# A change to a kernel

A Trainium2 kernel in raw Bass. Each change is traced through the code before it is run; then its result is given, and at the end why.

## The inputs

The reference program's inputs, by name, type and shape:

~~~text
L0_attn_x: float32 [8, 256, 128]
L0_attn_wq: float32 [128, 128]
L0_attn_wk: float32 [128, 128]
L0_attn_wv: float32 [128, 128]
L0_attn_wgq: float32 [128, 64]
L0_attn_wgk: float32 [128, 64]
L0_attn_wgv: float32 [128, 64]
L0_attn_r_out_w: float32 [64, 128]
L0_attn_gate_local_w: float32 [16, 8]
L0_attn_gate_remote_w: float32 [16, 8]
L0_attn_w_out: float32 [128, 128]
L0_ffn_Wg: float32 [128, 8]
L0_ffn_bg: float32 [8]
L0_ffn_W1: float32 [8, 128, 512]
L0_ffn_b1: float32 [8, 512]
L0_ffn_W2: float32 [8, 512, 128]
L0_ffn_b2: float32 [8, 128]
L0_c: float32 [8, 128]
L0_wmod: float32 [128, 768]
L1_attn_Wq: float32 [128, 128]
L1_attn_Wk: float32 [128, 128]
L1_attn_Wv: float32 [128, 128]
L1_attn_Wo: float32 [128, 128]
L1_ffn_w_gate: float32 [352, 128]
L1_ffn_w_up: float32 [352, 128]
L1_ffn_w_down: float32 [128, 352]
L1_c: float32 [8, 128]
L1_wmod: float32 [128, 768]
~~~

## The kernel

This version passes the check below. Parts that the changes do not touch are left out, as marked.

~~~python
from contextlib import ExitStack
import concourse.bass as bass
from concourse import mybir
ALU = mybir.AluOpType
ACT = mybir.ActivationFunctionType
BF16 = mybir.dt.bfloat16
F32 = mybir.dt.float32
I32 = mybir.dt.int32
F32R = mybir.dt.float32r
AX = mybir.AxisListType.X
P = 128
C = 128
B = 8
T = 2
# ... lines 15 to 18 left out
E = 8
HC = 4
FH = 352
FCH = [(0, 128), (128, 128), (256, 96)]
NEG = -1e30
PAD = 64
K_ID = 0
# ... lines 26 to 34 left out
K_END = K_TRI + 64
MODT = [(0, 0), (0, 1), (0, 3), (0, 4), (1, 0), (1, 1)]
def wait(eng, sem, value):
    if isinstance(value, int) and value <= 0:
        return
    eng.wait_ge(sem, value)
# ... lines 41 to 43 left out
    def __init__(self, eng, sem, start=0):
        self.eng, self.sem, self.n, self.it, self.per = eng, sem, start, None, 0
# ... lines 46 to 57 left out
def has(b, lo, hi):
    return not isinstance(b, int) or lo <= b < hi
# ... lines 60 to 67 left out
        for par in range(2):
# ... lines 69 to 78 left out
        last = nc.vector.bn_stats(stats[:, t, :], m["x"][:, t, :])
# ... lines 80 to 83 left out
        last = nc.vector.bn_aggr(mv[:, t, :], stats[:, t, :])
    last.then_inc(m["s_first_mv"], 1)
def first_rstd(nc, pool, m, i):
# ... lines 87 to 92 left out
    nc.gpsimd.tensor_tensor(rstd[:], veps[:, 0:T], m["mhalf"][:, 0:T], ALU.pow).then_inc(m["s_first_pool"], 1)
# ... lines 94 to 100 left out
def setup(nc, io, m, loads):
    with ExitStack() as ctx:
        def sb(name, shape, dt=F32):
            return ctx.enter_context(nc.sbuf_tensor(name, shape, dt))
        def sem(name):
            return ctx.enter_context(nc.semaphore(name))
        c_sb = sb("c_sb", [B, 2, C])
        c_exp = sb("c_exp", [B, 2, C])
        c_sig = sb("c_sig", [B, 2, C])
        c_silu = sb("c_silu", [B, 2, C])
        cT = sb("cT", [P, 2, B])
        wmod = [sb(f"wmod{i}", [P, 6 * C]) for i in range(2)]
        mod8 = sb("mod8", [B, 2, 6 * C])
        gsgn = sb("gsgn", [B, 2, 2, C])
        gabs = sb("gabs", [B, 2, 2, C])
# ... lines 116 to 127 stand in the diff
        @block.sync
        def _(sp):
            sp.dma_start(c_sb[:, 0, :], io["L0_c"]).then_inc(s_c, 16)
            sp.dma_start(c_sb[:, 1, :], io["L1_c"]).then_inc(s_c, 16)
            sp.dma_start(con[:], io["constants"]).then_inc(s_con, 16)
            sp.dma_start(wmod[0][:], io["L0_wmod"]).then_inc(s_wm, 16)
            sp.dma_start(wmod[1][:], io["L1_wmod"]).then_inc(s_wm, 16)
            sp.dma_start(m["x"][:], io["L0_attn_x"].rearrange("b (t p) f -> p (b t) f", p=P)).then_inc(loads["x"], 16)
# ... lines 136 to 153 stand in the diff
            act.dma_start(gcol[:, 0:1], io["L0_attn_gate_local_w"].rearrange("h (d a) -> (h d) a", a=1)).then_inc(s_wq, 16)
            act.dma_start(gcol[:, 1:2], io["L0_attn_gate_remote_w"].rearrange("h (d a) -> (h d) a", a=1)).then_inc(s_wq, 16)
            act.wait_ge(s_c, 32)
            nc.scalar.activation(c_exp[:], c_sb[:], ACT.Exp, scale=-1.0).then_inc(s_exp, 1)
            act.dma_start(m["wgq"][:], io["L0_attn_wgq"]).then_inc(s_w0, 16)
            act.dma_start(m["wgk"][:], io["L0_attn_wgk"]).then_inc(s_w0, 16)
            act.dma_start(m["wgv"][:], io["L0_attn_wgv"]).then_inc(s_w0, 16)
            act.dma_start(m["rout"][:], io["L0_attn_r_out_w"]).then_inc(s_w0, 16)
            act.dma_start(m["wo0"][:], io["L0_attn_w_out"]).then_inc(s_w0, 16)
# ... lines 163 to 169 stand in the diff
            act.wait_ge(s_w0, 16 * 7)
        @block.gpsimd
        def _(pool):
            link = Chain(pool, s_pool)
            nc.gpsimd.memset(m["hT"][:], 0.0)
            nc.gpsimd.memset(m["mhalf"][:], -0.5)
# ... lines 176 to 182 stand in the diff
                    last = nc.gpsimd.memset(m["GV"][k][64 * r:64 * r + 64, :, 9 * r + 8:9 * r + 9], 1.0)
                link(last)
            first_rstd(nc, pool, m, 0)
        @block.vector
        def _(dve):
            link = Chain(dve, s_chain)
            dve.wait_ge(s_exp, 1)
            link(nc.vector.tensor_scalar_add(c_sig[:], c_exp[:], 1.0))
            link(nc.vector.reciprocal(c_exp[:], c_sig[:]))
            nc.vector.tensor_tensor(c_silu[:], c_sb[:], c_exp[:], ALU.mult).then_inc(s_dve, 1)
            dve.wait_ge(s_pe, 1)
            nc.vector.tensor_copy(cT[:], ps[4][:, 0:2 * B].rearrange("p (l b) -> p l b", l=2)).then_inc(s_dve, 1)
            dve.wait_ge(s_wq, 16 * 3)
            dve.wait_ge(s_con, 16)
            for i in range(2):
                nc.vector.tensor_scalar(G[:, i, :], con[:, K_H:K_H + H], gcol[:, i:i + 1], None, ALU.mult)
            dve.wait_ge(s_pe, 2)
            nc.vector.tensor_copy(wqT0[:], ps[7][:, 0:128]).then_inc(s_dve, 1)
# ... lines 201 to 204 left out
            dve.wait_ge(s_pe, 3)
# ... lines 206 to 214 left out
            nc.vector.tensor_scalar_add(mod8[:, 1, 4 * C:5 * C], mod8[:, 1, 4 * C:5 * C], 1.0).then_inc(s_dve, 1)
            dve.wait_ge(loads["x"], 16)
            first_stats(nc, dve, m, 0)
            dve.wait_ge(s_pe, 4)
            for i, j in MODT:
# ... lines 220 to 232 stand in the diff
            pe.wait_ge(s_con, 16)
            pe.wait_ge(s_dve, 1)
            for i in range(2):
                last = nc.tensor.transpose(ps[4][:, B * i:B * i + B], c_silu[:, i, :], con[0:B, 0:B])
            last.then_inc(s_pe, 1)
            pe.wait_ge(s_wq, 16 * 3)
            nc.tensor.transpose(ps[7][:, 0:128], m["wq0"][:], ident).then_inc(s_pe, 1)
            pe.wait_ge(s_dve, 2)
            pe.wait_ge(s_wm, 32)
            for i in range(2):
                for j in range(2):
                    last = nc.tensor.matmul(ps[2 * i + j][0:B, 0:384], cT[:, i, :], wmod[i][:, 384 * j:384 * j + 384],
                                            start=True, stop=True)
            last.then_inc(s_pe, 1)
            for i, j in MODT:
                last = nc.tensor.matmul(ps[5][:, 48 * i + B * j:48 * i + B * j + B], wmod[i][:, C * j:C * j + C], cT[:, i, :],
                                        start=True, stop=True)
# ... lines 250 to 260 stand in the diff
    J = P // W
    KW = 2 * W
# ... lines 263 to 267 left out
    JOBS = ([(0, "V1", 0), (0, "T", 1), (1, "K", 1), (1, "RT", -1), (2, "Q0", 1), (2, "R", -1), (3, "Q1", 1), (3, "GA", 1),
# ... lines 269 to 272 left out
    with ExitStack() as ctx:
        def sb(name, shape, dt=F32):
            return ctx.enter_context(nc.sbuf_tensor(f"a{layer}_{name}", shape, dt))
        def pb(name):
            return ctx.enter_context(nc.psum_tensor(f"a{layer}_{name}", [P, 512], F32))
        def sem(name):
            return ctx.enter_context(nc.semaphore(f"a{layer}_{name}"))
# ... lines 280 to 311 left out
        hT, GV, con, identb, modT, x = (m[k] for k in ["hT", "GV", "con", "identb", "modT", "x"])
# ... lines 313 to 316 left out
        ident = con[:, K_ID:K_ID + 128]
        bankS = [pb("S0"), pb("S1")]
        bankT = [pb("T0"), pb("T1")]
# ... lines 320 to 322 left out
        filled = {name: sem(f"{name}_filled") for name in NAMES}
        read = {name: sem(f"{name}_read") for name in NAMES}
        s_scores, s_shift, s_prob, s_tr, s_pT, s_pv, s_oev = [sem(n) for n in [
            "scores_ready", "shifted", "probs_ready", "probs_transposed", "pT_ready", "pv_done", "O_read"]]
        NOE = NU if L0 else T
        s_mv, s_rstd, s_xn, s_pool4, s_rem, s_comb, s_x, s_loc, s_h2, s_coef = [sem(n) for n in [
# ... lines 329 to 335 stand in the diff
            away = (k - lag) // NU
            return NU * b + (k - lag), b + away, (k - lag) % NU, away
        def kind(u):
            return u % NT == 1, (u % NT) // 2
        @block.gpsimd
        def _(pool):
# ... lines 342 to 349 left out
                link(nc.gpsimd.tensor_tensor(rstd[:], veps[:], m["mhalf"][:, 0:T], ALU.pow))
# ... lines 351 to 407 left out
        def _(dve):
# ... lines 409 to 449 left out
            def read_o(n, b, u):
# ... lines 451 to 462 left out
                if lat:
# ... lines 464 to 466 left out
                    nc.vector.tensor_tensor(rem[:, t, :].rearrange("p (h d) -> p h d", d=HD), o[:, :, 0:8],
                                            recl[:].unsqueeze(2).to_broadcast([P, LATH, HD]), ALU.mult).then_inc(s_oev, 1)
# ... lines 469 to 489 left out
            def scale_remote(b):
# ... lines 491 to 493 left out
                nc.vector.tensor_tensor(remote[:].rearrange("p t (h d) -> p t h d", d=HD),
                                        bank_of["R"][:, 0:256].rearrange("p (t h d) -> p t h d", t=T, d=HD),
                                        coef[:, 1].unsqueeze(3).to_broadcast([P, T, H, HD]), ALU.mult).then_inc(read["R"], 1)
            def gate_y(b):
                dve.wait_ge(filled["Y"], b + 1)
                wait(dve, s_x, b)
                nc.vector.tensor_tensor(yg[:], bank_of["Y"][:, 0:256].rearrange("p (t c) -> p t c", t=T),
# ... lines 501 to 507 stand in the diff
                if has(ub, 0, B):
                    softmax_shift(n, u, (NU * par + u) % 4)
                if L0 and k == 3 and has(b - 1, 0, B):
                    scale_remote(b - 1)
                n3, ub3, u3, _ = near(b, k, 3)
# ... lines 513 to 518 left out
                    read_o(n3, ub3, u3)
                if k == 2 and has(b - 1, 0, B):
# ... lines 521 to 526 stand in the diff
            def prologue():
                stats_of(1)
            run(dve, NU, slot, prologue, [link])
        @block.scalar
        def _(act):
# ... lines 532 to 569 left out
            def slot(b, k, par):
# ... lines 571 to 574 left out
                n1, ub1, u1, _ = near(b, k, 1)
# ... lines 576 to 579 left out
                if has(b, 0, B):
                    n, _, u, _ = near(b, k, 0)
# ... lines 582 to 591 left out
        def _(pe):
            def bank_free(b, i):
                if not isinstance(b, int):
                    q = (i - 2) % len(JOBS)
                    _, name, db = JOBS[q]
                    pe.wait_ge(read[name], b + db + (1 if q < i else 0))
                    return
                for q in range(i % 2, len(JOBS), 2):
                    _, name, db = JOBS[q]
# ... lines 601 to 639 left out
                        last = nc.tensor.matmul(bank[:, 256 + 32 * t:288 + 32 * t], hT[:, PAD + P * t:PAD + P * t + P], m["WG"][:],
                                                start=True, stop=True)
# ... lines 642 to 696 left out
            def values(n, b, u, par):
# ... lines 698 to 716 left out
                        out, rhs = bankO[t][:, 18 * h:18 * h + 18], V[par][:, 2 * t:2 * t + 2, h, :]
                    last = nc.tensor.matmul(out, lhsT, rhs, start=True, stop=True)
# ... lines 719 to 724 stand in the diff
                nn, ubn, un, awayn = near(b, k, -1)
                if has(ubn, 0, B):
                    scores(nn, ubn, un, (par + awayn) % 2)
                n2, ub2, u2, away2 = near(b, k, 2)
                for step in range(2):
                    for i, name, jb in todo[step:step + 1]:
# ... lines 731 to 736 left out
def build(nc, io, out):
    with ExitStack() as ctx:
        def sb(name, shape, dt=F32):
            return ctx.enter_context(nc.sbuf_tensor(name, shape, dt))
        m = {
            "con": sb("con", [P, K_END]), "identb": sb("identb", [P, P], BF16), "maskb": sb("maskb", [P, K_Q0 - K_LOC0], BF16),
            "x": sb("x", [P, B * T, C]), "modT": sb("modT", [P, 2, 6, B]),
            "gates0": sb("gates0", [P, B, 2 * C]), "rows1": sb("rows1", [P, B, 4 * C]),
            "wq0": sb("wq0", [P, C]), "wk0": sb("wk0", [P, C]), "wv0": sb("wv0", [P, C]), "wo0": sb("wo0", [P, C]),
# ... lines 746 to 758 stand in the diff
        for name in ["s_first_stats", "s_first_mv", "s_first_pool", "s_first_rstd"]:
            m[name] = ctx.enter_context(nc.semaphore(name))
# ... lines 761 to 767 stand in the diff
        attention(nc, m, 1)
        quant_ffn(nc, m, loads, out)
PRODUCTS = [(0, 1), (1, 0), (0, 0)]
def experts(nc, io, m, loads):
    with ExitStack() as ctx:
        def sb(name, shape, dt=F32):
            return ctx.enter_context(nc.sbuf_tensor(f"e_{name}", shape, dt))
        def pb(name):
            return ctx.enter_context(nc.psum_tensor(f"e_{name}", [P, 512], F32))
        def sem(name):
            return ctx.enter_context(nc.semaphore(f"e_{name}"))
        stats, mv, veps, rstd = sb("stats", [P, T, 6]), sb("mv", [P, T, 2]), sb("veps", [P, T]), sb("rstd", [P, T])
        xn = sb("xn", [P, T, C])
        hTe = [sb(f"hT{k}", [P, T * P]) for k in range(2)]
# ... lines 782 to 789 left out
        top, lg, ex, tot = sb("top", [P, T]), sb("lg", [P, T, E]), sb("ex", [P, T, E]), sb("tot", [P, T])
# ... lines 791 to 793 left out
        bankF = pb("F")
        x, con, modT = m["x"], m["con"], m["modT"]
        ident = con[:, K_ID:K_ID + 128]
        s_hid, s_gelu, s_y, s_acc, s_ff, s_fe, s_mv, s_rstd, s_xn, s_lg, s_ex, s_sel, s_x, s_dch, s_pch = [sem(n) for n in [
            "hidden_ready", "gelu_done", "y_ready", "accumulated", "front_filled", "front_read", "stats_ready", "rstd_ready",
            "xn_ready", "logits_ready", "exp_ready", "weights_ready", "x_updated", "dve_chain", "pool_chain"]]
        s_hTs, s_w1h, s_w1s = [sem(n) for n in ["features_split", "w1_high", "w1_split"]]
        NF = 4
        fronts = [(1, "T"), (2, "G"), (5, "ST"), (6, "B2")]
        job = {name: i for i, (_, name) in enumerate(fronts)}
        block = ctx.enter_context(nc.Block())
        @block.sync
        def _(sp):
            for i, n in enumerate(["w_gate", "w_up"]):
                sp.dma_start(m["wraw1"][:, i, 0:2, :], io["L1_ffn_" + n][0:256, :].rearrange("(k p) f -> p k f", p=P)).then_inc(loads["q"], 16)
                sp.dma_start(m["wraw1"][0:96, i, 2, :], io["L1_ffn_" + n][256:FH, :]).then_inc(loads["q"], 16)
            sp.dma_start(m["wraw2"][:], io["L1_ffn_w_down"]).then_inc(loads["q"], 16)
        @block.gpsimd
        def _(pool):
            link = Chain(pool, s_pch)
            link.per_pair = 4
            def rstd_of(b):
                pool.wait_ge(s_mv, b)
                settle(pool)
                link(nc.gpsimd.tensor_scalar_add(veps[:], mv[:, :, 1], 1e-5))
                nc.gpsimd.tensor_tensor(rstd[:], veps[:], m["mhalf"][:, 0:T], ALU.pow).then_inc(s_rstd, 1)
            def update(b, par):
                pool.wait_ge(s_acc, E * (b + 1))
                wait(pool, s_x, b)
                link(nc.gpsimd.tensor_tensor(yg[:], acc[par][:], m["gates0"][:, b, C:2 * C].unsqueeze(1).to_broadcast([P, T, C]),
                                             ALU.mult))
                xt = x[:, bass.ds(T * b, T), :]
                nc.gpsimd.tensor_tensor(xt, xt, yg[:], ALU.add).then_inc(s_x, 1)
            def slot(b, k, par):
                if k == 0 and has(b, 1, B + 1):
                    update(b - 1, 1 - par)
                if k == 7 and has(b, -1, B - 2):
                    rstd_of(b + 2)
# ... lines 832 to 844 stand in the diff
                for t in range(T):
                    last = nc.vector.bn_stats(stats[:, t, :], x[:, T * b + t, :])
# ... lines 847 to 851 left out
            def normalise(b):
                dve.wait_ge(s_rstd, b)
                wait(dve, s_ff, NF * (b - 1) + 1)
                for t in range(T):
                    last = nc.vector.tensor_scalar(xn[:, t, :], x[:, T * b + t, :], mv[:, t, 0:1], rstd[:, t:t + 1],
                                                   ALU.subtract, ALU.mult)
# ... lines 858 to 866 stand in the diff
                link(nc.vector.reciprocal(tot[:], tot[:]))
                link(nc.vector.tensor_tensor(prb[:], ex[:], tot[:].unsqueeze(2).to_broadcast([P, T, E]), ALU.mult))
                other = prb[:].unsqueeze(2).to_broadcast([P, T, E, E])
                own = prb[:].unsqueeze(3).to_broadcast([P, T, E, E])
# ... lines 871 to 881 left out
                nc.vector.tensor_tensor(sel[par][:], prb[:], tot[:].unsqueeze(2).to_broadcast([P, T, E]), ALU.mult).then_inc(s_sel, 1)
            def accumulate(n, b, e, par):
                dve.wait_ge(s_y, n + 1)
                if e == 0:
                    dve.wait_ge(s_fe, NF * (b + 1))
# ... lines 887 to 893 left out
            def split_features(b, par):
                dve.wait_ge(s_fe, NF * b + 1)
                wait(dve, s_hid, HC * E * (b - 1))
                link(nc.vector.tensor_copy(hTs[par][0][:], hTe[par][:]))
                nc.vector.tensor_tensor(hTs[par][1][:], hTe[par][:], hTs[par][0][:].bitcast(F32), ALU.subtract).then_inc(s_hTs, 1)
            def split_weights(e):
                dve.wait_ge(s_w1h, e + 1)
                nc.vector.tensor_tensor(w1s[1][:, e], m["w1"][:, e], w1s[0][:, e].bitcast(F32), ALU.subtract).then_inc(s_w1s, 1)
            def slot(b, k, par):
# ... lines 903 to 917 left out
                if isinstance(b, int) and b == B - 2:
                    if k == 0:
                        dve.wait_ge(loads["q"], 16 * 5)
                    m["qw1"].step(k, 0, chain_w1, m["wraw1"][:].rearrange("p a k (g j) -> p (a k g) j", j=16))
                    m["qw2"].step(k, 0, chain_w2, m["wraw2"][:].rearrange("p (g j) -> p g j", j=16))
                if isinstance(b, int) and b == B - 1 and k == 0:
                    m["qw1"].rescale(dve, nc.vector, 0, m["wq"][:])
                    m["qw2"].rescale(dve, nc.vector, 0, m["wdq"][:])
                if isinstance(b, int) and b == B - 1 and k == 2:
# ... lines 927 to 932 stand in the diff
                logits(0)
                select(0, 0)
                stats_of(1)
            run(dve, E, slot, prologue, [link], 0, 1)
        @block.scalar
        def _(act):
            def feed_h(b, par):
                act.wait_ge(s_ff, NF * b + 1)
                nc.scalar.activation(hTe[par][:], bankF[:, 0:T * P], ACT.Identity,
                                     bias=modT[:, 0, 3, bass.ds(b, 1)], scale=modT[:, 0, 4, bass.ds(b, 1)]).then_inc(s_fe, 1)
            def gelu(n, e, par):
                wait(act, s_y, n - 1)
                for c in range(HC):
                    act.wait_ge(s_hid, HC * n + c + 1)
                    nc.scalar.activation(hid[e % 2][:, c, :], bankH[c][:, 0:T * P], ACT.Gelu_apprx_tanh,
                                         bias=m["b1T"][:, HC * e + c:HC * e + c + 1]).then_inc(s_gelu, 1)
            def high_weights(e):
                nc.scalar.copy(w1s[0][:, e], m["w1"][:, e]).then_inc(s_w1h, 1)
            def fronts_of(b, k, par):
                if k == 1:
                    feed_h(b, par)
                if k == 3:
                    act.wait_ge(s_fe, NF * b + job["G"] + 1)
                    wait(act, s_sel, b)
                    nc.scalar.activation(ex[:], lg[:], ACT.Exp).then_inc(s_ex, 1)
                if k == 5:
                    act.wait_ge(s_ff, NF * b + job["ST"] + 1)
                    nc.scalar.copy(selT[:], bankF[0:E, 0:T * P]).then_inc(s_fe, 1)
                if k == 6:
                    act.wait_ge(s_ff, NF * b + job["B2"] + 1)
                    wait(act, s_acc, E * (b - 1) + 1)
                    nc.scalar.copy(b2s[:], bankF[:, 0:T * C].rearrange("p (t c) -> p t c", t=T)).then_inc(s_fe, 1)
            def slot(b, k, par):
                e, nb = (k + 1) % E, b + (k + 1) // E
                if isinstance(b, int) and b == 0 and k < E - 3:
# ... lines 968 to 973 stand in the diff
                    first_norm(nc, act, m, 2)
            def prologue():
                act.wait_ge(loads["ffn"], 16 * 5)
                for e in range(2):
                    high_weights(e)
                for k in (1, 3):
# ... lines 980 to 987 stand in the diff
            def front(b, par, name):
                i = job[name]
                wait(pe, s_fe, NF * b + i)
                if name == "T":
                    first = isinstance(b, int) and b == 0
                    if not first:
                        pe.wait_ge(s_xn, b)
                    for t in range(T):
# ... lines 996 to 1004 stand in the diff
                    for t in range(T):
                        last = nc.tensor.transpose(bankF[0:E, P * t:P * t + P], sel[par][:, t, :], ident)
                else:
                    for t in range(T):
                        last = nc.tensor.matmul(bankF[:, C * t:C * t + C], selT[:, P * t:P * t + P], m["b2"][:], start=True, stop=True)
                last.then_inc(s_ff, 1)
            def hidden(n, e, par):
                for c in range(HC):
                    wait(pe, s_gelu, HC * (n - 1) + c + 1)
# ... lines 1014 to 1017 left out
            def output(n, e):
                pe.wait_ge(s_gelu, HC * (n + 1))
# ... lines 1020 to 1025 left out
            def slot(b, k, par):
                e, db = (k + 1) % E, (k + 1) // E
                if has(b + db, 0, B):
                    if db:
                        pe.wait_ge(s_hTs, b + 2)
                    if isinstance(b, int) and b == 0 and k < E - 1:
                        pe.wait_ge(s_w1s, e + 1)
# ... lines 1033 to 1038 stand in the diff
                            front(b + 1, 1 - par, name)
            def prologue():
                pe.wait_ge(loads["ffn"], 16 * 5)
                for _, name in fronts[0:2]:
                    front(0, 0, name)
# ... lines 1044 to 1051 stand in the diff
ROUND = 1.5 * 2.0 ** 22
class Chain2:
    def __init__(self, eng, sem, per_pair):
        self.eng, self.sem, self.n, self.it, self.per, self.per_pair = eng, sem, 0, None, 0, per_pair
    def mark(self, ins):
        ins.then_inc(self.sem, 1)
        self.n += 1
    def meet(self):
        self.eng.wait_ge(self.sem, self.n if self.it is None else self.it * self.per + self.n)
    enter, leave = Chain.enter, Chain.leave
class Quantiser:
    STEPS = 7
    def __init__(self, nc, ctx, name, n):
        def sb(s, shape):
            return ctx.enter_context(nc.sbuf_tensor(f"{name}_{s}", shape, F32))
# ... lines 1067 to 1069 left out
        self.scaled, self.rounded, self.done, self.chain = (ctx.enter_context(nc.semaphore(f"{name}_{s}"))
                                                            for s in ("scaled", "rounded", "quantised", "chain"))
    def step(self, k, i, chain, src3):
        v = self.nc.vector
        blocks = [P, self.n // 16, 16]
        if k > 0:
            chain.meet()
        if k == 0:
            wait(chain.eng, self.done, i)
            chain.mark(v.tensor_reduce(self.sc[:], src3, AX, ALU.max, apply_absolute_value=True))
        elif k == 1:
            chain.mark(v.tensor_scalar(self.sc[:], self.sc[:], 1.0 / 6.0, 1e-12, ALU.mult, ALU.max))
        elif k == 2:
            chain.mark(v.reciprocal(self.rs[:], self.sc[:]))
        elif k == 3:
            v.scalar_tensor_tensor(self.v[:].rearrange("p (g k) -> p g k", k=16), src3, TIE,
                                   self.rs[:].unsqueeze(2).to_broadcast(blocks), ALU.mult, ALU.mult).then_inc(self.scaled, 1)
        elif k == 4:
            chain.eng.wait_ge(self.scaled, i + 1)
            chain.mark(v.tensor_scalar(self.mag[:].bitcast(I32), self.v[:].bitcast(I32), EXPONENT, None, ALU.bitwise_and))
        elif k == 5:
            chain.mark(v.tensor_scalar(self.mag[:], self.mag[:], 1.0, ROUND, ALU.max, ALU.mult))
        elif k == 6:
            chain.mark(v.tensor_tensor(self.sum[:], self.v[:], self.mag[:], ALU.add))
        else:
            v.tensor_tensor(self.grid[:], self.sum[:], self.mag[:], ALU.subtract).then_inc(self.rounded, 1)
    def rescale(self, eng, v, i, out):
        eng.wait_ge(self.rounded, i + 1)
        v.tensor_tensor(out.rearrange("p (g k) -> p g k", k=16), self.grid[:].rearrange("p (g k) -> p g k", k=16),
                        self.sc[:].unsqueeze(2).to_broadcast([P, self.n // 16, 16]), ALU.mult).then_inc(self.done, 1)
def quant_ffn(nc, m, loads, out):
    with ExitStack() as ctx:
        def sb(name, shape, dt=F32):
            return ctx.enter_context(nc.sbuf_tensor(f"q_{name}", shape, dt))
        def sem(name):
            return ctx.enter_context(nc.semaphore(f"q_{name}"))
# ... lines 1106 to 1108 left out
        hq, hqT = sb("hq", [P, T * C]), sb("hqT", [P, T, P])
# ... lines 1110 to 1119 left out
        qx = Quantiser(nc, ctx, "qx", T * C)
        qu = Quantiser(nc, ctx, "qu", T * FH)
        x, con, rows = m["x"], m["con"], m["rows1"]
        ident = con[:, K_ID:K_ID + 128]
        (s_wT, s_wTe, s_xT, s_xTe, s_gu, s_sg, s_u, s_uT, s_uTe, s_y, s_yg, s_x, s_mv, s_rstd, s_xn, s_h, s_out, s_dch,
         s_pch) = [sem(n) for n in ["w_transposed", "w_ready", "x_transposed", "xT_ready", "gate_up_ready", "silu_ready", "u_ready",
                                    "u_transposed", "uT_ready", "y_ready", "yg_ready", "x_updated", "stats_ready", "rstd_ready",
                                    "xn_ready", "h_ready", "stored", "dve_chain", "pool_chain"]]
        block = ctx.enter_context(nc.Block())
        @block.sync
        def _(sp):
            for b in range(B):
                sp.wait_ge(s_x, b + 2)
                sp.dma_start(out[b].rearrange("(t p) f -> p t f", p=P), x[:, T * b:T * b + T, :]).then_inc(s_out, 16)
            sp.wait_ge(s_out, 16 * B)
        @block.gpsimd
        def _(pool):
            link = Chain(pool, s_pch)
            link.per_pair = 2 * 3
            def rstd_of(b):
                pool.wait_ge(s_mv, b)
                wait(pool, s_xn, b - 1)
                settle(pool)
                nc.gpsimd.tensor_scalar_mul(negmean[:], mv[:, :, 0], -1.0)
                link(nc.gpsimd.tensor_scalar_add(veps[:], mv[:, :, 1], 1e-5))
                link(nc.gpsimd.tensor_tensor(rstd[:], veps[:], m["mhalf"][:, 0:T], ALU.pow))
                nc.gpsimd.tensor_tensor(shift[:], rstd[:], negmean[:], ALU.mult).then_inc(s_rstd, 1)
            def modulate(b):
                first = isinstance(b, int) and b == 0
                if not first:
                    pool.wait_ge(s_xn, b)
                link(nc.gpsimd.tensor_tensor(xm[:], (m["first_xn"] if first else xn)[:], rows[:, b, 2 * C:3 * C].unsqueeze(1).to_broadcast([P, T, C]), ALU.mult))
# ... lines 1152 to 1162 stand in the diff
                if has(b, 1, B + 1):
                    pool.wait_ge(s_yg, b)
                    xt = x[:, bass.ds(T * (b - 1), T), :]
                    nc.gpsimd.tensor_tensor(xt, xt, yg[:], ALU.add).then_inc(s_x, 1)
            def prologue():
                nc.gpsimd.memset(yg[:], 0.0).then_inc(s_x, 1)
                for b in range(3):
# ... lines 1170 to 1175 stand in the diff
            link = Chain(dve, s_dch)
            link.per_pair = 2
            chain_x = Chain2(dve, qx.chain, 2 * 6)
            chain_u = Chain2(dve, qu.chain, 2 * 6)
            h3 = h[:].rearrange("p t (g k) -> p (t g) k", k=16)
# ... lines 1181 to 1188 left out
                    last = nc.vector.bn_aggr(mv[:, t, :], stats[:, t, :])
                last.then_inc(s_mv, 1)
# ... lines 1191 to 1201 stand in the diff
                    dve.wait_ge(s_sg, b + 1)
                    wait(dve, qu.scaled, b)
                    nc.vector.tensor_tensor(u[:].rearrange("p (t f) -> p t f", t=T), guv[:, :, 1, 0:FH], sg[:], ALU.mult)\
# ... lines 1205 to 1214 stand in the diff
                if has(b, 1, B + 1):
                    dve.wait_ge(s_y, b)
                    dve.wait_ge(s_x, b)
                    nc.vector.tensor_tensor(yg[:], bankY[:, 0:T * C].rearrange("p (t c) -> p t c", t=T),
                                            rows[:, b - 1, 3 * C:4 * C].unsqueeze(1).to_broadcast([P, T, C]), ALU.mult)\
                        .then_inc(s_yg, 1)
# ... lines 1221 to 1227 stand in the diff
        def _(act):
            def normalise(b):
# ... lines 1230 to 1235 left out
            def move_x(b):
                act.wait_ge(s_xT, b + 1)
                wait(act, s_gu, b)
                nc.scalar.copy(hqT[:], bankX[:, 0:T * P].rearrange("p (t q) -> p t q", t=T)).then_inc(s_xTe, 1)
            def silu(b):
                act.wait_ge(s_gu, b + 1)
                nc.scalar.activation(sg[:], guv[:, :, 0, 0:FH], ACT.Silu).then_inc(s_sg, 1)
# ... lines 1243 to 1267 left out
        def _(pe):
# ... lines 1269 to 1345 left out
def kernel(**inputs):
# ... lines 1347 to 1350 left out
    arrays, io = {}, {}
    for name in _INS:
        a = np.ascontiguousarray(inputs[name])
        arrays[f"in_{name}"] = a
        io[name] = nc.dram_tensor(f"in_{name}", a.shape, mybir.dt.from_np(a.dtype), kind="ExternalInput").ap()
    arrays["constants"] = constants(np)
    io["constants"] = nc.dram_tensor("constants", (P, K_END), F32, kind="ExternalInput").ap()
# ... lines 1358 to 1361 left out
~~~

## The check

Each version is built for the chip and then run in the instruction-level simulator with its race detector on. The run must end, and the outputs must be finite and agree with the reference within bounds. A version can fail by a data race, a semaphore race, a deadlock, NaN or inf, wrong values, a read of memory that it has not written, or a refusal by the build. The simulator fills memory that was never written with NaN and refuses most reads of bytes that still belong to an earlier tile.

## Change 1, to the kernel above

~~~diff
--- before.py
+++ after.py
@@ -116,12 +116,10 @@
         wqT0 = sb("wqT0", [P, C])
         gcol = sb("gcol", [P, 2])
         G = sb("G", [P, 2, H])
-        wraw = sb("wraw", [P, 4, C])
-        b1row = sb("b1row", [E * HC, C])
         ps = [ctx.enter_context(nc.psum_tensor(f"su{i}", [P, 512], F32)) for i in range(8)]
-        s_con, s_c, s_wm, s_wq, s_w0, s_w1, s_exp, s_pe, s_dve, s_chain, s_pool, s_mod = [
-            sem(n) for n in ["ld_const", "ld_c", "ld_wmod", "ld_wq0", "ld_w0", "ld_w1", "c_exp_done", "pe_filled", "dve_done",
-                             "dve_chain", "pool_done", "mod_stored"]]
+        s_con, s_c, s_wm, s_wq, s_w0, s_exp, s_pe, s_dve, s_chain, s_pool = [
+            sem(n) for n in ["ld_const", "ld_c", "ld_wmod", "ld_wq0", "ld_w0", "c_exp_done", "pe_filled", "dve_done",
+                             "dve_chain", "pool_done"]]
         con = m["con"]
         ident = con[:, K_ID:K_ID + 128]
         block = ctx.enter_context(nc.Block())
@@ -136,18 +134,10 @@
             sp.dma_start(m["wk0"][:], io["L0_attn_wk"]).then_inc(s_w0, 16)
             sp.dma_start(m["wv0"][:], io["L0_attn_wv"]).then_inc(s_w0, 16)
             for i, n in enumerate(["Wq", "Wk", "Wv", "Wo"]):
-                sp.dma_start(wraw[:, i, :], io["L1_attn_" + n]).then_inc(s_w1, 16)
-            sp.dma_start(b1row[:], io["L0_ffn_b1"].rearrange("e (c p) -> (e c) p", p=P)).then_inc(s_w1, 16)
+                sp.dma_start(m["wraw"][:, i, :], io["L1_attn_" + n]).then_inc(loads["w1"], 16)
+            sp.dma_start(m["b1row"][:], io["L0_ffn_b1"].rearrange("e (c p) -> (e c) p", p=P)).then_inc(loads["w1"], 16)
             sp.wait_ge(s_dve, 4)
-            sp.dma_start(m["mod_dram"], mod8[:]).then_inc(s_mod, 16)
-            sp.wait_ge(s_mod, 16)
-            rows = m["mod_dram"].rearrange("b l (a j c) -> b l a j c", a=2, j=3)
-            for a in range(2):
-                sp.dma_start(m["gates0"][:, :, C * a:C * a + C], rows[:, 0, a, 2, :].unsqueeze(0).to_broadcast([P, B, C]))\
-                    .then_inc(loads["rows"], 16)
-            sp.dma_start(m["rows1"][:], m["mod_dram"][:, 1, 2 * C:6 * C].unsqueeze(0).to_broadcast([P, B, 4 * C]))\
-                .then_inc(loads["rows"], 16)
-            sp.wait_ge(loads["x"], 16)
+            sp.dma_start(m["mod_dram"], mod8[:]).then_inc(loads["mod"], 16)
         @block.scalar
         def _(act):
             act.dma_start(m["wq0"][:], io["L0_attn_wq"]).then_inc(s_wq, 16)
@@ -163,7 +153,7 @@
             act.dma_start(m["w1"][:], io["L0_ffn_W1"].rearrange("e f n -> f e n")).then_inc(loads["ffn"], 16)
             act.dma_start(m["w2"][:], io["L0_ffn_W2"].rearrange("e (c p) f -> p (e c) f", p=P)).then_inc(loads["ffn"], 16)
             act.dma_start(m["wg"][:], io["L0_ffn_Wg"]).then_inc(loads["ffn"], 16)
-            act.dma_start(m["bg"][:], io["L0_ffn_bg"].rearrange("(a e) -> a e", a=1)).then_inc(loads["ffn"], 16)
+            act.dma_start(m["bg"][:], io["L0_ffn_bg"].rearrange("(a e) -> a e", a=1).to_broadcast([P, E])).then_inc(loads["ffn"], 16)
             act.dma_start(m["b2"][:], io["L0_ffn_b2"]).then_inc(loads["ffn"], 16)
             act.wait_ge(loads["x"], 16)
             first_norm(nc, act, m, 0)
@@ -176,7 +166,6 @@
             for k in range(2):
                 last = nc.gpsimd.memset(m["GV"][k][:], 0.0)
             link(last)
-            link(nc.gpsimd.memset(m["ones"][:], 1.0))
             link(nc.gpsimd.memset(m["wraw1"][96:128, :, 2, :], 0.0))
             for r in range(2):
                 for k in range(2):
@@ -220,13 +209,7 @@
                 last = nc.vector.tensor_scalar_add(m["modT"][:, i, j, :], ps[5][:, 48 * i + B * j:48 * i + B * j + B],
                                                    1.0 if j % 3 == 1 else 0.0)
             dve.wait_ge(s_pe, 5)
-            nc.vector.tensor_copy(m["WG"][:], ps[4][:, 0:32])
-            dve.wait_ge(s_pe, 6)
-            for j in range(2):
-                nc.vector.tensor_copy(m["WqD1"][:, :, j, :], ps[6][:, 0:128].rearrange("p (g f) -> p g f", g=2))
-            nc.vector.tensor_copy(m["w1T"][:], ps[6][:, 128:512].rearrange("p (w f) -> p w f", w=3))
-            dve.wait_ge(s_pe, 7)
-            nc.vector.tensor_copy(m["b1T"][:], ps[7][:, 0:E * HC]).then_inc(s_dve, 1)
+            nc.vector.tensor_copy(m["WG"][:], ps[4][:, 0:32]).then_inc(s_dve, 1)
             dve.wait_ge(s_dve, 5)
         @block.tensor
         def _(pe):
@@ -250,11 +233,6 @@
             last.then_inc(s_pe, 1)
             pe.wait_ge(s_dve, 3)
             nc.tensor.matmul(ps[4][:, 0:32], wqT0[:], G[:].rearrange("p a h -> p (a h)"), start=True, stop=True).then_inc(s_pe, 1)
-            pe.wait_ge(s_w1, 16 * 5)
-            for i in range(4):
-                last = nc.tensor.transpose(ps[6][:, 128 * i:128 * i + 128], wraw[:, i, :], ident)
-            last.then_inc(s_pe, 1)
-            nc.tensor.transpose(ps[7][:, 0:E * HC], b1row[:], con[0:E * HC, 0:E * HC]).then_inc(s_pe, 1)
 def attention(nc, m, layer):
     L0 = layer == 0
     W = 32 if L0 else 64
@@ -329,7 +307,19 @@
             "stats_ready", "rstd_ready", "xn_ready", "pooled_ready", "rem_ready", "comb_ready", "x_updated",
             "local_done", "windows_ready", "coef_ready"]]
         s_ones, s_dch, s_pch = sem("ones_set"), sem("dve_chain"), sem("pool_chain")
+        s_turned, s_taken = sem("later_weights_transposed"), sem("later_weights_read")
+        loads = m["loads"]
         block = ctx.enter_context(nc.Block())
+        if L0:
+            @block.sync
+            def _(sp):
+                sp.wait_ge(loads["mod"], 16)
+                rows = m["mod_dram"].rearrange("b l (a j c) -> b l a j c", a=2, j=3)
+                for a in range(2):
+                    sp.dma_start(m["gates0"][:, :, C * a:C * a + C], rows[:, 0, a, 2, :].unsqueeze(0).to_broadcast([P, B, C]))\
+                        .then_inc(loads["rows"], 16)
+                sp.dma_start(m["rows1"][:], m["mod_dram"][:, 1, 2 * C:6 * C].unsqueeze(0).to_broadcast([P, B, 4 * C]))\
+                    .then_inc(loads["rows"], 16)
         def jobs(b, k):
             return [(name, b + db) for at, name, db in JOBS if at == k and has(b + db, 0, B)]
         def near(b, k, lag):
@@ -501,7 +491,7 @@
                                         gates_b[:, b, 0:C].unsqueeze(1).to_broadcast([P, T, C]), ALU.mult).then_inc(read["Y"], 1)
             def slot(b, k, par):
                 if L0 and k == 0 and isinstance(b, int) and b == 1:
-                    dve.wait_ge(m["ld_rows"], 16 * 3)
+                    dve.wait_ge(loads["rows"], 16 * 3)
                 if k == GATE[0] and has(b - GATE[1], 0, B):
                     gate_y(b - GATE[1])
                 n, ub, u, _ = near(b, k, 0)
@@ -521,6 +511,12 @@
                     combine(b - 1, 1 - par)
                 if k == (3 if L0 else 5) and has(b, 0, B - 2):
                     stats_of(b + 2)
+                if L0 and isinstance(b, int) and b == -1 and k == 4:
+                    dve.wait_ge(s_turned, 1)
+                    for j in range(2):
+                        nc.vector.tensor_copy(m["WqD1"][:, :, j, :], bankT[0][:, 0:128].rearrange("p (g f) -> p g f", g=2))
+                    nc.vector.tensor_copy(m["w1T"][:], bankT[0][:, 128:512].rearrange("p (w f) -> p w f", w=3))
+                    nc.vector.tensor_copy(m["b1T"][:], bankT[1][:, 0:E * HC]).then_inc(s_taken, 1)
                 if isinstance(b, int) and b == B and k == 1:
                     dve.wait_ge(s_x, 1)
                     first_stats(nc, dve, m, 2 * layer + 1)
@@ -719,6 +715,13 @@
                 last.then_inc(s_pv, 1)
             def slot(b, k, par):
                 todo = [(i, name, b + db) for i, (at, name, db) in enumerate(JOBS) if at == k]
+                if L0 and isinstance(b, int) and b == -1 and k == 4:
+                    pe.wait_ge(loads["w1"], 16 * 5)
+                    for i in range(4):
+                        nc.tensor.transpose(bankT[0][:, 128 * i:128 * i + 128], m["wraw"][:, i, :], ident)
+                    nc.tensor.transpose(bankT[1][:, 0:E * HC], m["b1row"][:], con[0:E * HC, 0:E * HC]).then_inc(s_turned, 1)
+                if L0 and isinstance(b, int) and b == 0 and k == 1:
+                    pe.wait_ge(s_taken, 1)
                 n1, ub1, u1, away1 = near(b, k, 1)
                 if has(ub1, 0, B):
                     turn(n1, u1, (NU * ((par + away1) % 2) + u1) % 4)
@@ -746,13 +749,13 @@
             "wgq": sb("wgq", [P, 64]), "wgk": sb("wgk", [P, 64]), "wgv": sb("wgv", [P, 64]), "rout": sb("rout", [64, C]),
             "WG": sb("WG", [P, 32]), "WqD0": sb("WqD0", [P, 4, 4, 32]), "WqD1": sb("WqD1", [P, 2, 2, 64]),
             "w1T": sb("w1T", [P, 3, C]), "b1T": sb("b1T", [P, E * HC]),
-            "w1": sb("w1", [P, E, HC * P]), "w2": sb("w2", [P, E * HC, C]), "wg": sb("wg", [P, E]), "bg": sb("bg", [1, E]),
-            "b2": sb("b2", [E, C]), "wraw1": sb("wraw1", [P, 2, 3, C]), "wraw2": sb("wraw2", [P, FH]),
-            "hT": sb("hT", [P, PAD + T * P + PAD]), "ones": sb("ones", [1, P]), "mhalf": sb("mhalf", [P, 2]),
+            "w1": sb("w1", [P, E, HC * P]), "w2": sb("w2", [P, E * HC, C]), "wg": sb("wg", [P, E]), "bg": sb("bg", [P, E]),
+            "b2": sb("b2", [E, C]), "wraw1": sb("wraw1", [P, 2, 3, C]), "wraw": sb("wraw", [P, 4, C]), "b1row": sb("b1row", [E * HC, C]), "wraw2": sb("wraw2", [P, FH]),
+            "hT": sb("hT", [P, PAD + T * P + PAD]), "mhalf": sb("mhalf", [P, 2]),
             "GV": [sb(f"GV{k}", [P, 4, 18]) for k in range(2)],
         }
-        loads = {k: ctx.enter_context(nc.semaphore(f"ld_{k}")) for k in ["x", "ffn", "q", "rows"]}
-        m["ld_rows"] = loads["rows"]
+        loads = {k: ctx.enter_context(nc.semaphore(f"ld_{k}")) for k in ["x", "ffn", "q", "rows", "w1", "mod"]}
+        m["loads"] = loads
         for name, shape in [("stats", [P, T, 6]), ("mv", [P, T, 2]), ("veps", [P, 2 * T]), ("rstd", [P, T]), ("shift", [P, T]),
                             ("xn", [P, T, C])]:
             m["first_" + name] = sb("first_" + name, shape)
@@ -761,7 +764,6 @@
         m["qw1"], m["qw2"] = Quantiser(nc, ctx, "qw1", 2 * 3 * C), Quantiser(nc, ctx, "qw2", FH)
         m["wq"], m["wdq"] = sb("wq", [P, 2 * 3 * C]), sb("wdq", [P, FH])
         m["mod_dram"] = nc.dram_tensor("modulation", (B, 2, 6 * C), F32, kind="Internal").ap()
-        m["ld_x"] = loads["x"]
         setup(nc, io, m, loads)
         attention(nc, m, 0)
         experts(nc, io, m, loads)
@@ -832,13 +834,13 @@
                 if isinstance(b, int) and b == B - 1 and k == 2:
                     first_rstd(nc, pool, m, 2)
             def prologue():
-                pool.wait_ge(m["ld_rows"], 16 * 3)
+                pool.wait_ge(loads["rows"], 16 * 3)
                 rstd_of(1)
             run(pool, E, slot, prologue, [link], 0, 1)
         @block.vector
         def _(dve):
             link = Chain(dve, s_dch)
-            link.per_pair = 2 * (13 + 1)
+            link.per_pair = 2 * (13 + 2)
             chain_w1, chain_w2 = Chain2(dve, m["qw1"].chain, 0), Chain2(dve, m["qw2"].chain, 0)
             def stats_of(b):
                 wait(dve, s_xn, b - 1)
@@ -858,9 +860,11 @@
                 last.then_inc(s_xn, 1)
             def logits(b):
                 dve.wait_ge(s_ff, NF * b + job["G"] + 1)
-                l3 = bankF[:, 0:T * E].rearrange("p (t e) -> p t e", t=T)
-                link(nc.vector.tensor_reduce(top[:], l3, AX, ALU.max))
-                nc.vector.tensor_tensor(lg[:], l3, top[:].unsqueeze(2).to_broadcast([P, T, E]), ALU.subtract).then_inc(s_fe, 1)
+                wait(dve, s_ex, b)
+                link(nc.vector.tensor_tensor(lg[:], bankF[:, 0:T * E].rearrange("p (t e) -> p t e", t=T),
+                                             m["bg"][:].unsqueeze(1).to_broadcast([P, T, E]), ALU.add))
+                link(nc.vector.tensor_reduce(top[:], lg[:], AX, ALU.max))
+                nc.vector.tensor_tensor(lg[:], lg[:], top[:].unsqueeze(2).to_broadcast([P, T, E]), ALU.subtract).then_inc(s_fe, 1)
             def select(b, par):
                 dve.wait_ge(s_ex, b + 1)
                 link(nc.vector.tensor_reduce(tot[:], ex[:], AX, ALU.add))
@@ -927,6 +931,7 @@
                     dve.wait_ge(s_x, 1)
                     first_stats(nc, dve, m, 2)
             def prologue():
+                dve.wait_ge(loads["ffn"], 16 * 5)
                 split_weights(0)
                 split_features(0, 0)
                 split_weights(1)
@@ -968,6 +973,9 @@
                     high_weights(k + 3)
                 if has(nb, 0, B):
                     gelu(E * b + k + 1, e, par)
+                if isinstance(b, int) and b == 0 and k == 0:
+                    for job_slot in (5, 6):
+                        fronts_of(0, job_slot, 0)
                 if has(b, 0, B - 1):
                     fronts_of(b + 1, k, 1 - par)
                 if isinstance(b, int) and b == B - 1 and k == 4:
@@ -980,8 +988,6 @@
                     fronts_of(0, k, 0)
                 gelu(0, 0, 0)
                 high_weights(2)
-                for k in (5, 6):
-                    fronts_of(0, k, 0)
             run(act, E, slot, prologue, ahead=0, after=1)
         @block.tensor
         def _(pe):
@@ -996,9 +1002,8 @@
                         last = nc.tensor.transpose(bankF[:, P * t:P * t + P], (m["first_xn"] if first else xn)[:, t, :], ident)
                 elif name == "G":
                     for t in range(T):
-                        out = bankF[:, E * t:E * t + E]
-                        nc.tensor.matmul(out, hTe[par][:, P * t:P * t + P], m["wg"][:], start=True, stop=False)
-                        last = nc.tensor.matmul(out, m["ones"][:], m["bg"][:], start=False, stop=True)
+                        last = nc.tensor.matmul(bankF[:, E * t:E * t + E], hTe[par][:, P * t:P * t + P], m["wg"][:],
+                                                start=True, stop=True)
                 elif name == "ST":
                     pe.wait_ge(s_sel, b + 1)
                     settle(pe)
@@ -1033,6 +1038,9 @@
                     hidden(E * b + k + 1, e, (par + db) % 2)
                 if has(b, 0, B):
                     output(E * b + k, k)
+                if isinstance(b, int) and b == 0 and k == 0:
+                    for _, name in fronts[2:4]:
+                        front(0, 0, name)
                 if has(b, 0, B - 1):
                     for at, name in fronts:
                         if at == k:
@@ -1044,8 +1052,6 @@
                 pe.wait_ge(s_w1s, 1)
                 pe.wait_ge(s_hTs, 1)
                 hidden(0, 0, 0)
-                for _, name in fronts[2:4]:
-                    front(0, 0, name)
             run(pe, E, slot, prologue, ahead=0, after=1)
 TIE = 1.0 - 2.0 ** -24
 EXPONENT = 0x7F800000
@@ -1152,11 +1158,16 @@
                 wait(pool, qx.scaled, b)
                 nc.gpsimd.tensor_tensor(h[:], xm[:], rows[:, b, C:2 * C].unsqueeze(1).to_broadcast([P, T, C]), ALU.add)\
                     .then_inc(s_h, 1)
+            def rescale_x(b):
+                wait(pool, s_xT, b)
+                qx.rescale(pool, nc.gpsimd, b, hq[:])
             def slot(after, k, par):
                 b = after - 1
                 if has(b, 0, B - 3):
                     rstd_of(b + 3)
                     modulate(b + 3)
+                if has(b, 0, B - 2):
+                    rescale_x(b + 2)
                 if has(b, 0, B):
                     wait(pool, s_uT, b)
                     qu.rescale(pool, nc.gpsimd, b, uq[:])
@@ -1170,6 +1181,8 @@
                     if b > 0:
                         rstd_of(b)
                     modulate(b)
+                    if b > 0:
+                        rescale_x(b - 1)
             run(pool, 1, slot, prologue, [link], -1, 2)
         @block.vector
         def _(dve):
@@ -1191,11 +1204,7 @@
             def step_x(k, b):
                 if k == 0:
                     dve.wait_ge(s_h, b + 1)
-                if k < 8:
-                    qx.step(k, b, chain_x, h3)
-                else:
-                    wait(dve, s_xT, b)
-                    qx.rescale(dve, nc.vector, b, hq[:])
+                qx.step(k, b, chain_x, h3)
             def slot(after, k, par):
                 b = after - 1
                 if has(b, 0, B):
@@ -1205,10 +1214,10 @@
                         .then_inc(s_u, 1)
                 if has(b, 0, B - 3):
                     stats_of(b + 3)
-                for k in range(9):
+                for k in range(8):
                     if has(b, 0, B - 2):
                         step_x(k, b + 2)
-                    if has(b, 0, B) and k < 8:
+                    if has(b, 0, B):
                         if k == 0:
                             dve.wait_ge(s_u, b + 1)
                         qu.step(k, b, chain_u, u3)
@@ -1221,7 +1230,7 @@
             def prologue():
                 for b in range(1, 3):
                     stats_of(b)
-                    for k in range(9):
+                    for k in range(8):
                         step_x(k, b - 1)
             run(dve, 1, slot, prologue, [link, chain_x, chain_u], -1, 2)
         @block.scalar
~~~

### Trace

1. Hunks in order.
- Setup: `wraw` and `b1row` leave setup's stack, and `s_w1` and `s_mod` go.
- Setup sync: the L1 weights load into `m["wraw"]`, and `L0_ffn_b1` into `m["b1row"]`, on `loads["w1"]`. `mod8` is stored to `mod_dram` on `loads["mod"]`. The wait, the three row loads and the `loads["x"]` wait leave.
- `bg` becomes a [P, E] broadcast, and `ones` is dropped.
- Setup DVE/PE: the L1 and `b1row` transposes (ps[6], ps[7]) and their copies leave.
- `attention`: new semaphores `s_turned` and `s_taken`, and a sync body that issues the row loads. The L1 and `b1row` transposes go into `bankT[0]` and `bankT[1]` at b=-1, k=4.
- `build`: names and sizes.
- `experts`: bias added on DVE, `per_pair` 2*(13+2), fronts ST and B2 of batch 0 moved into slot (0,0).
- `quant_ffn`: the x rescale moves from DVE to GpSimd.

2. Logits. The bias matmul (`start=False`) is gone, and `last = nc.tensor.matmul(... start=True, stop=True)` stands alone. DVE adds `m["bg"]`, one PSUM and one SBUF input, which is legal. Who fills all 128 partitions of `bg`? The `to_broadcast([P, E])` DMA does, and DVE's new `dve.wait_ge(loads["ffn"], 16 * 5)` precedes the first `logits(0)`. There were two `link`s where there was one before this change minus one; that is one more per batch and two per pair, so 26+2 becomes 26+4, matching 2*(13+2). Rewriting `lg` early is barred by `wait(dve, s_ex, b)`. Closed.

3. Fronts at (0,0). Could this cycle?
- PE runs hidden(1), output(0), then ST and B2.
- ST needs `s_fe` 2 and `s_sel` 1. DVE's `select(0, 0)` in its prologue needs `s_ex` 1, given by ACT's prologue k=3.
- ACT in slot 0 runs gelu(1), which needs `s_hid` up to 8 from hidden(1), issued before ST. It then runs fronts 5 and 6.
- B2 needs `s_fe` 3, which ACT's front 5 gives.
- DVE's accumulate e=0 needs `s_fe` 4, which front 6 gives.
- hidden(1) needs `s_w1s` 2, from DVE's `split_weights(1)` in the prologue.

The next front, T of batch 1, is at k=1, after B2, so the order of `bankF` uses holds. No cycle shows in the printed lines.

4. L1 transposes in attention 0. Does anything else use bankT at b=-1? `turn` is guarded by `has(ub1, 0, B)`; with lag 1 its first use is b=0, k=1, and that slot has `pe.wait_ge(s_taken, 1)` ahead of it. DVE reads only after `s_turned` 1, which is on the last PE transpose; the Trainium skill's TensorE page says matmuls complete in program order, so the earlier four are covered. Inputs: `pe.wait_ge(loads["w1"], 16 * 5)` matches four weights plus `b1row`. Widths: 4*128 = 512 fp32 is one bank, and 32 columns fill part of the other. PE at k=4 waits for no DVE work placed after the copies, so no cycle follows there. NU's definition is left out; `k == 4` needs NU of at least 5, which the visible lines neither confirm nor deny.

5. Rescale of x on GpSimd. Operands `grid`, `sc` and `hq` are SBUF, and the op is a float32 `mult`, which the passing pool code already runs on GpSimd in `modulate`, so the engine is legal.
- Prologue: the pool runs modulate(0), rstd(1), modulate(1), rescale_x(0), then rstd(2), modulate(2), rescale_x(1).
- DVE: stats(1), x steps 0 (need `s_h` 1), stats(2), x steps 1 (need `s_h` 2 and `done` 1).
- modulate(1) needs `scaled` 1, from DVE step 3 of batch 0. modulate(2) needs `scaled` 2, which follows `done` 1.
- Slot b=0: rescale_x(2) needs `rounded` 3 and `s_xT` 2, and stands before `qu.rescale(0)`.

Could PE hold the second x transpose until after u(0) is transposed? That would lock, but PE's body is left out, so nothing is concluded. Marks per batch remain 6, so 2*6 holds; the pool's links remain three per batch. The next step 0 overwrites `sc` only after `done`. Closed on the printed lines.

6. Row loads. The new sync body opens with `sp.wait_ge(loads["mod"], 16)`, so DRAM `mod_dram` is read after its store. DVE's first use of `gates0` is guarded by `dve.wait_ge(loads["rows"], 16 * 3)` at b=1, k=0, and the experts pool waits on the same count. The readers are ordered. The x load no longer has SP's wait, but ACT's and DVE's waits on `loads["x"]` remain.

7. Lifetimes over the end of setup. `wraw` and `b1row` moved into `m`, since their DMAs now outlive setup. What of `mod8`? It is still `mod8 = sb("mod8", [B, 2, 6 * C])` on setup's own ExitStack. Its reader is `sp.dma_start(m["mod_dram"], mod8[:]).then_inc(loads["mod"], 16)`, now the last line of setup's sync body. Formerly `sp.wait_ge(s_mod, 16)` stood there. No wait on `loads["mod"]` remains in setup: DVE ends on `s_dve` 5, ACT on `s_w0`, and neither counts that store.

8. Could the block end drain the DMA? The DMA page of the Trainium skill says the completion semaphore is the ordering a kernel author has, so SP reaching the end of its stream is only issue. The passing code's explicit waits at the ends of bodies, such as `act.wait_ge(s_w0, 16 * 7)`, fit this.

9. Is the storage reused? Setup's stack in bytes per partition before `mod8`: four [B,2,C] tensors of 1024 give 4096, `cT` 64, `wmod` 2*3072 = 6144, together 10304. `mod8` takes 6144, up to 16448, on partitions 0 to 7. On leaving setup these bytes are free, and `attention(nc, m, 0)` opens its own stack of `a0_` tensors from the same base. Their list is left out, so the exact overlapping tensor cannot be named, but attention 0 holds double-buffered V, Q and K work, probabilities, `rem`, `remote`, `yg` and others; reaching past 10304 bytes is very likely.

10. Are attention's writes ordered after the store? Only SP waits for `loads["mod"]`. DVE learns of it through `loads["rows"]` at b=1, k=0. Everything that ACT, DVE and GpSimd write in the b=-1 and b=0 slots precedes that, with no path from the store's completion. The store starts only after `s_dve` 4, late in setup, so it can still be reading. A write on partitions 0 to 7 there is unordered with the DMA's read.

11. Forecast. The fault ranked first is the `mod8` store whose read outlives the tensor, met early in attention 0 by the race detector; wrong modulation rows would be a later consequence. The `s_xT` order in the pool is a possible lock only in unseen PE code and comes later. A pass would need attention 0 to leave bytes 10304 to 16448 unwritten until b=1, or an unseen wait for the store. A data race is expected.

Verdict before the run: it fails with a data race (chance of passing: 24 in 100).

### Result

The version failed with a data race.

~~~text
RaceCondition: Single-core race (core 0)
WRITE(a0_Km1) without proper synchronization with prior op READ(mod8) that updates ld_mod to 16, but this WRITE only waited on ld_mod >= 0. The prior op is SDMA packets on HWDGE queue of SP (qSPDynamicHW) engines 0,1,2,3,4,5,6,7 (#13 on engine 0).
Prior Instruction I-66 :  SP DMACopy wait:S[dve_done]>=4 out=[dt.float32@modulation_set:[[1536, 8], [1, 1536]]] in=[dt.float32@mod8_set:[[1536, 8], [1, 1536]]] queue=qSPDynamicHW mode=Copy oob_is_err=True cce_op=AluOpType.bypass single_packet=False ant_dge_precooked=True  update:S[ld_mod]+=16
Current Instruction I-1177 : ACT Activation wait:S[a0_K_filled]>=2 out=[dt.float32@a0_Km1_set:[[2048, 128], [256, 8], [1, 64]]] in=[dt.float32@a0_J0_set:[[512, 128], [1, 512]], 0, dt.float32@con_set+1024:[[1116, 128], [1, 1]], 0] func=ActivationFunctionType.Copy 
~~~

## Trying a fix

Steps 7 to 10 found this fault. The prior READ(mod8), I-66, is the setup store that adds 16 to `ld_mod`; I-1177, an ACT write of `a0_Km1`, waited on `ld_mod >= 0`. Setup must wait for that store before `mod8` is freed; a wait costs no SBUF, unlike moving the tensor.

~~~diff
--- before.py
+++ after.py
@@ -139,4 +139,5 @@
             sp.wait_ge(s_dve, 4)
             sp.dma_start(m["mod_dram"], mod8[:]).then_inc(loads["mod"], 16)
+            sp.wait_ge(loads["mod"], 16)
         @block.scalar
         def _(act):
~~~

The wait holds SP inside setup's block until the full 16 of the store has arrived, so nothing in attention 0 can write over `mod8` before it is read. The row loads and L1 weight loads still outlive setup, into tensors held in `m`. No new deadlock: the store needs only `s_dve` 4. Space is unchanged. The remaining risk is a fault hidden so far, in the moved transposes or the x rescale, whose PE side is left out. Chance of passing: 80 in 100.

The patched version passed the check.

The run confirms that no other fault shows in the simulator once the store is awaited; the patched version was not run on a chip. The patch cures the fault and gives up the overlap of the store with attention 0. The "must" in the text before the patch is too strong: keeping `mod8` in `m` would also do, at a cost in SBUF. The row loads do not outlive setup, as that text has it: attention 0's own sync body issues them. The loads on `loads["w1"]` and on `loads["ffn"]` are issued in setup without a wait there. The other hunks passed together, and none was tested alone.

## Why change 1 failed

The bytes of a tensor on setup's own ExitStack may be written by a compute instruction for another tensor only when every DMA that reads the old one is known to be complete. The rule comes from the code and the message, and the Trainium skill's DMA page agrees: completion is known only from the full semaphore increment. Before the change, `sp.wait_ge(s_mod, 16)` in setup's sync body protected these bytes.

On a chip the access is equally unordered, so `mod_dram` could receive attention data; whether the store would in fact still be reading is not run.

The trace in hindsight. The forecast was right. Steps 7 to 10 decided it: tensor lifetime, the missing wait, and the reuse. The byte sums in step 9 recount correctly (4096 + 64 + 6144 = 10304; plus 6144 is 16448). Step 9 left open which attention tensor overlaps, because the list is left out; the message supplies that name.

Step 2 is false in "two `link`s where there was one before this change minus one": `logits` had one and now has two; its 26+2 and 26+4 are right.

The pass of the patched version, which keeps these lines, settles for the simulator the doubts on `k == 4` in step 4 and on `s_xT` in step 5. Both rested on left-out lines; neither is a fault in that version.

To carry over. When a change moves the wait for a DMA store out of the scope that owns its source tensor, check that the tensor outlives the store, or that every later writer of the freed bytes is ordered behind the store's completion semaphore.
